# Spreading normalisation, operand differences and row-peak scaling over the steps of a block, and slicing the Pool engine's down-projection sums

A Trainium2 kernel in raw Bass, reviewed for correctness before it was run.

## The reference

~~~python
import numpy as np
import jax
import jax.numpy as jnp
def _softmax(x, axis=-1):
    return jax.nn.softmax(x, axis=axis)
def _gelu(x):
    return jax.nn.gelu(x, approximate=True)
def _silu(x):
    return jax.nn.silu(x)
def _sigmoid(x):
    return jax.nn.sigmoid(x)
def _layernorm(x, axis=-1, eps=1e-05):
    m = jnp.mean(x, axis=axis, keepdims=True)
    v = jnp.var(x, axis=axis, keepdims=True)
    return (x - m) / jnp.sqrt(v + eps)
def _scatter_add(tgt, idx, src, axis=0):
    return tgt.at[idx].add(src)
def _segment_sum(src, seg, n):
    return jax.ops.segment_sum(src, seg, n)
kernel_name = 'mk_cond_seq_d1_seqx_r2_8b4419'
def setup_inputs(seed: int=0):
    np.random.seed(seed)
    _w = jnp.asarray
    def _rec_inputs():
        import jax
        import jax.numpy as jnp
        _rk = jax.random.key(seed)
        x = -0.0003929 + 0.9999 * jax.random.normal(jax.random.fold_in(_rk, 1), (4, 1024, 512), jnp.float32)
        _lenS = 1024 - jax.random.randint(jax.random.fold_in(_rk, 7), (4,), 0, max(1, 1024 // 4) + 1, jnp.int32)
        _lenS2 = 1024 - jax.random.randint(jax.random.fold_in(_rk, 8), (4,), 0, max(1, 1024 // 4) + 1, jnp.int32)
        cond_256 = -0.0209273 + 1.04763 * jax.random.normal(jax.random.fold_in(_rk, 11), (4, 128), jnp.float32)
        return (x, cond_256)
    x, cond_256 = _rec_inputs()
    def _L0_cond_setup():
        import jax, jax.numpy as jnp
        import numpy as np
        EPS = 1e-06
        def act_quant(x):
            scale = 127.0 / jnp.clip(jnp.max(jnp.abs(x), axis=-1, keepdims=True), 1e-05, None)
            return jnp.clip(jnp.round(x * scale), -128.0, 127.0) / scale
        def weight_quant(w):
            scale = 1.0 / jnp.clip(jnp.mean(jnp.abs(w)), 1e-05, None)
            return jnp.clip(jnp.round(w * scale), -1.0, 1.0) / scale
        key = jax.random.key(seed)
        k0, k1, k2, k3, k4 = jax.random.split(key, 5)
        B, S, D, FF, C = (4, 2048, 512, 2048, 128)
        return {'x': jax.random.normal(k0, (B, S, D), jnp.float32), 'cond': jax.random.normal(k1, (B, C), jnp.float32), 'norm_w': jax.random.normal(k2, (D, C), jnp.float32) * 0.02, 'up_w': jax.random.normal(k3, (2 * FF, D), jnp.float32) * 0.02, 'down_w': jax.random.normal(k4, (D, FF), jnp.float32) * 0.02}
    _L0_cond_all = _L0_cond_setup()
    _L0_cond_in = {k: v for k, v in _L0_cond_all.items() if k in ('norm_w', 'up_w', 'down_w')}
    del _L0_cond_all
    return {'x': x, 'cond_256': cond_256, 'L0_cond_norm_w': _L0_cond_in['norm_w'], 'L0_cond_up_w': _L0_cond_in['up_w'], 'L0_cond_down_w': _L0_cond_in['down_w']}
def reference(x, cond_256, L0_cond_norm_w, L0_cond_up_w, L0_cond_down_w):
    import jax
    import jax.numpy as jnp
    def _L0_cond_ref(x, cond, norm_w, up_w, down_w):
        import jax, jax.numpy as jnp
        import numpy as np
        EPS = 1e-06
        def act_quant(x):
            scale = 127.0 / jnp.clip(jnp.max(jnp.abs(x), axis=-1, keepdims=True), 1e-05, None)
            return jnp.clip(jnp.round(x * scale), -128.0, 127.0) / scale
        def weight_quant(w):
            scale = 1.0 / jnp.clip(jnp.mean(jnp.abs(w)), 1e-05, None)
            return jnp.clip(jnp.round(w * scale), -1.0, 1.0) / scale
        scale = cond @ norm_w.T + 1.0
        ms = jnp.mean(x * x, axis=-1, keepdims=True)
        h = x * (scale[:, None, :] * jax.lax.rsqrt(ms + EPS))
        u = h @ up_w.T
        val, gate = jnp.split(u, 2, axis=-1)
        h = val * jax.nn.gelu(gate, approximate=False)
        hq = h + jax.lax.stop_gradient(act_quant(h) - h)
        wq = down_w + jax.lax.stop_gradient(weight_quant(down_w) - down_w)
        y = hq @ wq.T
        return y + x
    x = _L0_cond_ref(x, cond_256, L0_cond_norm_w, L0_cond_up_w, L0_cond_down_w)
    return x
_drawn_inputs = setup_inputs
def setup_inputs(seed=0):
    import zlib
    import numpy as np
    out = dict(_drawn_inputs(seed))
    spreads = {}
    factors = {}
    for name, (base, spread) in spreads.items():
        noise = np.random.default_rng([zlib.crc32(name.encode()), seed]).standard_normal(out[name].shape)
        drawn = base * np.exp(spread * noise) if base else spread * noise
        out[name] = jnp.asarray(drawn.astype(out[name].dtype))
    for name, factor in factors.items():
        out[name] = (out[name] * factor).astype(out[name].dtype)
    return out
~~~

## The kernel before

This version passed the check below.

Parts that the change does not touch are left out, as marked.

~~~python
import math
from contextlib import ExitStack
import concourse.bass as bass
from concourse import mybir
P = 128
Q = 32
ALU = mybir.AluOpType
ACT = mybir.ActivationFunctionType
F32 = mybir.dt.float32
I32 = mybir.dt.int32
FP16 = mybir.dt.float16
BF16 = mybir.dt.bfloat16
FP8 = mybir.dt.float8e4
AX = mybir.AxisListType
ROUND = 1.5 * 2.0 ** 23
EXPONENT = 0x7F800000
RSQRT_SEED = 0x5F3759DF
W_TOP = 2.0 ** 14
X_TOP = 2.0 ** 8
EPS = 1e-6
QMAX = 127.0
STEP16 = 2.0 ** -24
CLIP = 1e-5
# ... lines 24 to 26 left out
NOP = 7
# ... lines 28 to 36 left out
):
    T, D = x_rows.shape
    NB, _, cols = x_cols.shape
    C, B = cond_t.shape
    J = up_t.shape[0]
    KT = D // P
    TB = T // NB
    HB = TB // 2
    TT = TB // P
    WJ = 2 * KT * P
    WO = NOP * 2 * P
    WA = 4 * 2 * P
    WS = 4 * 2 * P
    WL = WA + WS
    PAD = 2 * P
    XO = NOP * 2 * HB
    PER_B = NB // B
    DC = WJ // D
    ND = J // DC
    NJ = NB * J
    LS = 4
    RS = 4
    NV = 3
    NG = 2
# ... lines 61 to 63 left out
    SUM_AT = (20, 21, 22, 23, 24, 25, 26, 27, 28, 30, 31, 32, 33, 36, 37, 38)
    SUM_PLACE = (2, 3, 0, 1) * 4
    SUM_AHEAD = (2, 2, 1) + (2,) * 10 + (4, 4, 4)
# ... lines 67 to 70 left out
    def sevens(n):
        return n - 2 * J
    def made(c):
        if c < 2:
            return (XB11, XB12, XB21, XB22)
        return (XB11, XT1, XT2, XT3, XB21, XB22, XN4)
    def made_before(c):
        return sum(len(made(k)) for k in range(c))
    def made_at(c, k):
        return made_before(c) + made(c).index(k) + 1
    Q_ORDER = [*range(2, J), 0, 1]
    Q_AT = {j: k for k, j in enumerate(Q_ORDER)}
    Q_FIRST = 3
    Q_COUNT = (2,) * 8
    D_AT = 10
    LOAD_DOWN_AT = (10, 10, 11, 11, 11, 12, 12, 14, 15, 16, 17, 17, 18, 18, 18, 19)
    LOW_DOWN_AT = (12, 13, 14, 15, 15, 16, 16, 16, 17, 17, 18, 18, 18, 19, 19, 20)
    NR = 7
    RS_DRAM = 4
    V_FIRST = 2
    def h_home(b, j):
        return J + j if j < 2 and b % 2 == 1 else j
    D_SEVEN = range(2, NB - 1)
    D_START = 11
    HD = D // 2
    NK = J // 2
    K_ORDER = [*range(1, NK), 0]
    PAIR = ((0, 2), (1, 3))
    def d_index(b):
        return b - D_SEVEN[0]
    def d_pairs(b):
        return 2 if b < NB - 2 else 1
    def d_chunk(n, since):
# ... lines 104 to 109 left out
    with ExitStack() as ctx:
        def sb(name, shape, dt):
            return ctx.enter_context(nc.sbuf_tensor(name, shape, dt))
        def sem(name):
            return ctx.enter_context(nc.semaphore(name))
        rs_dram = nc.dram_tensor("rs_dram", [NB, P * TT], F32, kind="Internal").ap()
        lo_dram = nc.dram_tensor("w_lo_dram", [J, P, WL], FP16, kind="Internal").ap()
# ... lines 117 to 183 left out
        ps_v = ctx.enter_context(nc.psum_tensor("ps_v", [P, NV, TB], F32))
        ps_g = ctx.enter_context(nc.psum_tensor("ps_g", [P, NG, TB], F32))
        ps_y = ctx.enter_context(nc.psum_tensor("ps_y", [P, 2, TB], F32))
        ps_m = ctx.enter_context(nc.psum_tensor("ps_m", [P, TB], F32))
# ... lines 188 to 268 left out
        y_done = sem("y_done")
        RS_STEPS = 11
        PEAK_STEPS = 11
        def by_vector(b):
            return V_FIRST <= b < NB - 1
        def scaled_before(b):
            return sum(1 for k in range(b) if not by_vector(k))
        def dequants(b):
            return sum(TT if by_vector(k) else 1 for k in range(b + 1))
        def spread_rs_at(c):
            return {1: 6, 2: J - 1}.get(c, (c - 1) * J)
        def rsqrt_at(c):
            return {1: 5, 2: 14, 3: J + 14, 4: 2 * J + 13}.get(c, (c - 2) * J + 11)
        def rs_away(c):
            return 1 if c == RS_DRAM else 2
        def squares_at(c, i):
            return {1: 1, 2: 9, 3: J - 1, 4: 2 * J + 9}.get(c, (c - 2) * J + 6) + i
        def xs_tile(c, i):
            return (c - 2) * TT + i - 2
        def y_tile(c, i):
            return c * TT + i
        def operand(k):
            return {
                XB11: xt[:, 0:2, 0:HB],
                XB12: xt[:, 0:2, HB:TB],
                XT1: ta[:],
                XT2: tb[:],
                XT3: xt[:, 0:2, HB:TB],
                XB21: xt[:, 2:4, 0:HB],
                XB22: xt[:, 2:4, HB:TB],
                XN4: ta[:],
            }[k]
        def x_part(parts, c, k):
# ... lines 302 to 323 left out
        def _(sp):
# ... lines 325 to 361 left out
            def load_xs(c, i):
# ... lines 363 to 365 left out
                if c > RS_DRAM and i < 2:
                    sp.wait_ge(xn_ready, c * KT)
                if c == 4 and i < 2:
                    stored, count = sum_store(J - 2 + t % 2)
# ... lines 370 to 374 left out
            def load_rs(c):
                sp.wait_ge(rs_stored, 16 * (c - RS_DRAM + 1))
                sp.dma_start(xs[:, 0, :], rs_dram[c].unsqueeze(0).to_broadcast([P, P * TT])).then_inc(rs_loaded, 16)
            def load_late(k):
# ... lines 379 to 495 left out
        def _(pe):
            met = set()
            def product(n, op, xop, bank, half, start=False):
                b, j = divmod(n, J)
                if (b, xop) not in met:
# ... lines 501 to 511 left out
                return last
            def plain(n, op, xops, bank, start=False):
                b, j = divmod(n, J)
                for xop in xops:
# ... lines 516 to 548 left out
            def direct_second(n):
                if n >= 1:
                    plain(n, OA12, (XB21, XB22), ps_g[:, n % NG, :]).then_inc(gate_ready, 1)
                    plain(n, OA22, (XB21, XB22), ps_v[:, n % NV, :]).then_inc(val_ready, 1)
                else:
                    product(n, OA12, XB21, ps_g[:, n % NG, :], 0)
                    product(n, OA22, XB21, ps_v[:, n % NV, :], 0)
                    product(n, OA12, XB22, ps_g[:, n % NG, :], 1).then_inc(gate_ready, 1)
                    product(n, OA22, XB22, ps_v[:, n % NV, :], 1).then_inc(val_ready, 1)
            def first_pair(n):
                pe.wait_ge(lo_loaded[n % LS], 16 * ((n - J) // LS + 1))
# ... lines 560 to 564 left out
                product(n, OA11, XB11, bank, 0, start=True)
                product(n, OS1, XT1, bank, 1).then_inc(pair_ready, 1)
            def second(n):
                pe.wait_ge(pair_copied, 2 * (sevens(n) + 1))
                product(n, OS2, XT2, ps_v[:, n % NV, :], 0).then_inc(u2_ready, 1)
            def third(n):
                pe.wait_ge(g_seeded, sevens(n) + 1)
                product(n, OS3, XT3, ps_v[:, n % NV, :], 0).then_inc(u3_ready, 1)
            def gates(n):
                bank = ps_g[:, n % NG, :]
                product(n, OA12, XB21, bank, 0)
                product(n, OS4, XB22, bank, 1).then_inc(gate_ready, 1)
            def fourth(n):
                pe.wait_ge(v2_ready, sevens(n) + 1)
                product(n, OA22, XN4, ps_v[:, n % NV, :], 0).then_inc(val_ready, 1)
            def turn(k, column):
                return pe.transpose(ps_y[:, 1, k * P:(k + 1) * P], column.to_broadcast([P, P]), ident[:])
# ... lines 582 to 590 left out
            def spread_rs(c):
                pe.wait_ge(rs_ready, c + 1)
                if c >= 1:
                    pe.wait_ge(xn_ready, c * KT)
                if c >= 3:
                    pe.wait_ge(q_ready, (c - 2) * J)
# ... lines 597 to 599 left out
            def turn_max(b):
                pe.wait_ge(h_max_ready, (b + 1) * J)
                pe.wait_ge(xn_ready, min(b + 3, RS_DRAM) * KT)
                pe.wait_ge(q_ready, b * J)
                for i in range(TT):
                    last = pe.transpose(ps_m[:, i * P:(i + 1) * P], h_max[:, i * P:(i + 1) * P], ident[:])
                last.then_inc(max_rows, 1)
            def spread_scale(b):
# ... lines 608 to 610 left out
                last.then_inc(scale_rows, 1)
            def down(b, i, part=range(J)):
                r = y_row(b, i)
                if i == 0:
# ... lines 615 to 617 left out
                if y_tile(b, i) >= 2:
                    pe.wait_ge(y_done, y_tile(b, i) - 1)
                for j in part:
                    last = pe.matmul(ps_y[:, i % 2, :], q[:, j * TB + r * P:j * TB + (r + 1) * P],
                                     dw[:, j * D:(j + 1) * D], start=(j == 0), stop=(j == J - 1))
                if part[-1] == J - 1:
                    last.then_inc(y_ready, 1)
            def d_product(to, left, right, start=False):
                for k in range(NK):
                    last = pe.matmul(to, left[:, k, :], right[:, k, :], start=start and k == 0, stop=k == NK - 1,
                                     skip_group_check=True)
                return last
            def d_low(half):
                return ps_y[:, 0, half * HD:(half + 1) * HD]
            def d_high(half):
                return ps_y[:, 1, half * HD:(half + 1) * HD]
            def d_pair(b, p):
                x = d_index(b)
                if x == 0 and p == 0:
                    pe.wait_ge(dt_step, 4)
                pe.wait_ge(ds_step, 3 * NK * (x + 1))
                pe.wait_ge(y_done, b * TT + 2 * p)
                d_product(d_low(0), q_parts[:, :, 0, 0, p, :], d_b[:, :, 0, 0, :], start=True)
                d_product(d_low(1), d_s1[:, p], d_t[:, 0]).then_inc(dp_ready, 1)
            def d_second(b, p):
                pe.wait_ge(dp_copied, 2 * (2 * d_index(b) + p + 1))
                d_product(d_low(0), d_s2[:, p], d_t[:, 1]).then_inc(du2_ready, 1)
            def d_third(b, p):
                pe.wait_ge(dg_seeded, 2 * d_index(b) + p + 1)
                d_product(d_low(0), q_parts[:, :, 0, 1, p, :], d_t[:, 2]).then_inc(du3_ready, 1)
            def d_gates(b, p):
                d_product(d_high(0), q_parts[:, :, 1, 0, p, :], d_b[:, :, 1, 0, :])
                pe.wait_ge(ds4_ready, 2 * d_index(b) + p + 1)
                d_product(d_high(1), q_parts[:, :, 0, 0, p, :], d_b[:, :, 1, 1, :]).then_inc(y_ready, 1)
            def d_fourth(b, p):
                pe.wait_ge(dv2_ready, 2 * d_index(b) + p + 1)
                d_product(d_low(0), q_parts[:, :, 1, 1, p, :], d_t[:, 3]).then_inc(y_ready, 1)
            pe.wait_ge(consts_loaded, 32)
            for kt in range(KT):
                last = pe.matmul(ps_y[:, 0, kt * B:(kt + 1) * B], norm_sb[:, kt * P:(kt + 1) * P], cond_sb,
                                 start=True, stop=True)
            last.then_inc(cs_matmul, 1)
            pe.wait_ge(ident_ready, 3)
            pe.wait_ge(cs_peak, 1)
            turn(2, peak[:, 2:3]).then_inc(cs_rows, 1)
# ... lines 663 to 668 left out
            keep_busy(12)
            pe.wait_ge(xn_ready, 1)
            keep_busy(10)
            pe.wait_ge(xn_ready, 2)
            keep_busy(10)
            pe.wait_ge(x_hi_ready, 1)
# ... lines 675 to 745 left out
        def _(act):
# ... lines 747 to 753 left out
            def d_copies(b, p):
                act.wait_ge(dp_ready, 2 * d_index(b) + p + 1)
                act.copy(ps_y[:, 1, 0:HD], ps_y[:, 0, 0:HD]).then_inc(dp_copied, 1)
                act.copy(d_copy[p], ps_y[:, 0, HD:D]).then_inc(dp_copied, 1)
# ... lines 758 to 788 left out
            def order_rs(c):
                act.wait_ge(rs_loaded, 16 * (c - RS_DRAM + 1))
                act.copy(xs[:, 1, :].rearrange("p (i q) -> p i q", i=TT),
                         xs[:, 0, :].rearrange("p (q i) -> p i q", i=TT)).then_inc(rs_rows, 1)
            def high(c, k):
                if k in (XB11, XB12):
                    act.wait_ge(xn_ready, c * KT + 2)
                elif k in (XB21, XB22):
                    act.wait_ge(xn_ready, c * KT + 4)
                else:
                    act.wait_ge(t_ready, (c - 2) * 4 + {XT1: 1, XT2: 2, XT3: 3, XN4: 4}[k])
                if c >= 2:
                    act.wait_ge(val_ready, (c - 1) * J)
# ... lines 802 to 812 left out
            def sum_high(k):
                act.wait_ge(s_step, 4 * (k + 1))
                act.wait_ge(val_ready, J + min(k + 2, J))
                act.activation(w_hi[:, wb(k) + WA - PAD:wb(k) + WO].rearrange("p (a n) -> p a n", a=2), sum_raw(k), ACT.Copy,
                               scale=w_scale[:, k:k + 1]).then_inc(ws_hi_ready, 1)
# ... lines 818 to 823 left out
            def low_down(k):
                act.wait_ge(d_pass, 2 * k + 2)
                act.activation(dw[:, k * D:(k + 1) * D], down_raw[k % NR], ACT.Copy, bias=-ROUND,
                               saturate=False).then_inc(dw_ready, 1)
            square(0, 0)
            square(0, 1)
# ... lines 830 to 837 left out
            for n in range(NJ + 2):
# ... lines 839 to 853 left out
                    gelu(n - 1)
                if b == 0:
                    if j == 9:
                        high(1, XB11)
                        high(1, XB12)
                    if j == 10:
                        high(1, XB21)
                        high(1, XB22)
                for k in range(J):
                    if n == SUM_AT[k]:
                        sum_high(k)
                if 1 <= b < NB - 1:
                    if j == 2:
                        high(b + 1, XB11)
                        high(b + 1, XT1)
                    if j == (2 if b < 3 else 5):
                        high(b + 1, XT2)
                    if j == (2 if b < 3 else 8):
                        high(b + 1, XT3)
                    if j == (3 if b < 3 else 9):
                        high(b + 1, XB21)
                        high(b + 1, XB22)
                    if j == (3 if b < 3 else 11):
                        high(b + 1, XN4)
                for c in range(1, NB):
                    for i in range(TT):
                        if n == squares_at(c, i):
                            square(c, i)
                for c in range(RS_DRAM, NB):
                    if n == rsqrt_at(c) + rs_away(c) + 2:
                        order_rs(c)
                if 2 <= n < 2 + ND:
                    sum_down(n - 2)
                for k in range(J):
                    if n == LOW_DOWN_AT[k]:
                        low_down(k)
        @block.gpsimd
        def _(pool):
            pool.memset(ident[:], 0.0).then_inc(ident_ready, 1)
            pool.wait_ge(ident_ready, 1)
            pool.affine_select(out=ident[:], in_=ident[:], compare_op=ALU.not_equal, fill=1.0, base=0,
                               pattern=[[-1, P]], channel_multiplier=1).then_inc(ident_ready, 1)
            pool.wait_ge(ident_ready, 2)
            pool.tensor_copy(ident_top, ident[:]).then_inc(ident_ready, 1)
            def sum_weights(k):
# ... lines 899 to 901 left out
                pool.wait_ge(s_step, 4 * k + 1)
                pool.tensor_tensor(a21, a11, a21, ALU.subtract).then_inc(s_step, 1)
                pool.wait_ge(s_step, 4 * k + 2)
                pool.tensor_tensor(a11, a22, a11, ALU.subtract).then_inc(s_step, 1)
                pool.wait_ge(s_step, 4 * k + 3)
                pool.tensor_tensor(a12, a12, a11, ALU.subtract).then_inc(s_step, 1)
            def weight_clamp(j):
                pool.wait_ge(w_peak, j + 1)
                if j >= 2:
                    pool.wait_ge(w_rows, j - 1)
                pool.tensor_scalar(peak_top[:, j % 2:j % 2 + 1], peak[:, j % 2:j % 2 + 1], 2.0 ** -100, 2.0 ** 110,
                                   ALU.max, ALU.min).then_inc(w_clamped, 1)
            def weight_unscale(j):
                pool.wait_ge(w_scaled, j + 1)
# ... lines 916 to 921 left out
            def quantize_down(k):
                part = down_raw[k % NR]
                pool.wait_ge(down_loaded[k % NR], (k // NR + 1) * 16)
                pool.tensor_scalar(part, part, d_scale[:], ROUND, ALU.mult, ALU.add).then_inc(d_pass, 1)
                pool.wait_ge(d_pass, 2 * k + 1)
                pool.tensor_scalar(part, part, ROUND + 1.0, ROUND - 1.0, ALU.min, ALU.max).then_inc(d_pass, 1)
            def low_first(k):
                pool.wait_ge(x_hi_ready, made_at(0, k))
                pool.wait_ge(x_lo_ready, made_at(0, k) - 1)
                pool.tensor_tensor(x_part(x_lo, 0, k), operand(k), x_part(x_hi, 0, k),
                                   ALU.subtract).then_inc(x_lo_ready, 1)
            weight_clamp(0)
            weight_unscale(0)
            low_first(XB12)
            weight_clamp(1)
            low_first(XB22)
            for n in range(J):
                if n + 1 < J:
                    weight_unscale(n + 1)
                if n + 2 < J:
                    weight_clamp(n + 2)
                if n == D_AT + 1:
                    pool.wait_ge(d_scale_ready, 1)
                if D_AT + 1 <= n:
                    quantize_down(n - D_AT - 1)
            for k in range(J - D_AT - 1, J):
                quantize_down(k)
            for k in range(J):
                sum_weights(k)
            def down_terms():
                b11, b12, b21, b22 = [d_b[:, :, i // 2, i % 2, :] for i in range(4)]
                pool.wait_ge(ws_ready, J)
                pool.tensor_tensor(d_t[:, 0], b12, b11, ALU.subtract, saturate=False).then_inc(dt_step, 1)
                pool.wait_ge(dt_step, 1)
                pool.tensor_tensor(d_t[:, 1], b22, d_t[:, 0], ALU.subtract, saturate=False).then_inc(dt_step, 1)
                pool.tensor_tensor(d_t[:, 2], b22, b12, ALU.subtract, saturate=False).then_inc(dt_step, 1)
                pool.wait_ge(dt_step, 2)
                pool.tensor_tensor(d_t[:, 3], b21, d_t[:, 1], ALU.subtract, saturate=False).then_inc(dt_step, 1)
            def sum_tokens(b, k):
                x = d_index(b)
                base = 3 * (NK * x + K_ORDER.index(k))
                r = d_pairs(b)
                a11, a21, a22 = [q_parts[:, k, o, half, 0:r] for o, half in ((0, 0), (0, 1), (1, 1))]
                pool.wait_ge(q_ready, b * J + Q_AT[2 * k + 1] + 1)
                if x >= 1:
                    pool.wait_ge(dv2_ready, 2 * x)
                pool.tensor_tensor(d_s1[:, 0:r, k, :], a21, a22, ALU.add).then_inc(ds_step, 1)
                pool.wait_ge(ds_step, base + 1)
                pool.tensor_tensor(a21, a11, a21, ALU.subtract).then_inc(ds_step, 1)
                pool.tensor_tensor(d_s2[:, 0:r, k, :], d_s1[:, 0:r, k, :], a11, ALU.subtract).then_inc(ds_step, 1)
            def sum_last(b, p):
                x = d_index(b)
                pool.wait_ge(dp_ready, 2 * x + p + 1)
                pool.wait_ge(ds_step, 3 * NK * (x + 1))
                pool.tensor_tensor(q_parts[:, :, 0, 0, p, :], q_parts[:, :, 1, 0, p, :], d_s2[:, p],
                                   ALU.subtract).then_inc(ds4_ready, 1)
            down_terms()
            for b in D_SEVEN:
                for k in K_ORDER:
                    sum_tokens(b, k)
                for p in range(d_pairs(b)):
                    sum_last(b, p)
        @block.vector
        def _(dve):
            def power_of_two(slot, step, count, top, scale):
                a, p = peak_all[:, slot:slot + 1], p2[:, slot:slot + 1]
                dve.wait_ge(step, count)
                dve.tensor_scalar(p.bitcast(I32), a.bitcast(I32), EXPONENT, None, ALU.bitwise_and).then_inc(step, 1)
# ... lines 990 to 1000 left out
            def weight_low(j):
# ... lines 1002 to 1006 left out
                dve.scalar_tensor_tensor(out=w_lo[:, (j % LS) * WL:(j % LS) * WL + WA], in0=raw[j % RS],
                                         scalar=w_scale[:, j:j + 1], in1=w_hi[:, wb(j) - PAD:wb(j) - PAD + WA],
                                         op0=ALU.mult, op1=ALU.subtract).then_inc(w_ready, 1)
            def sum_low(k):
                dve.wait_ge(ws_hi_ready, k + 1)
# ... lines 1012 to 1015 left out
                dve.scalar_tensor_tensor(out=sum_tile(k).rearrange("p (a n) -> p a n", a=2), in0=sum_raw(k),
                                         scalar=w_scale[:, k:k + 1],
                                         in1=w_hi[:, wb(k) + WA - PAD:wb(k) + WO].rearrange("p (a n) -> p a n", a=2),
                                         op0=ALU.mult, op1=ALU.subtract).then_inc(ws_ready, 1)
            def rsqrt(c):
                base = c * RS_STEPS
# ... lines 1022 to 1027 left out
                dve.tensor_scalar(ms[:], sumsq[:], 1.0 / D, EPS, ALU.mult, ALU.add).then_inc(rs_step, 1)
                dve.wait_ge(rs_step, base + 1)
                dve.tensor_scalar(rs_t[:].bitcast(I32), ms[:].bitcast(I32), 1, None,
                                  ALU.logical_shift_right).then_inc(rs_step, 1)
                dve.wait_ge(rs_step, base + 2)
                dve.tensor_scalar(rs[:].bitcast(I32), rs_t[:].bitcast(I32), -1.0, float(RSQRT_SEED),
                                  ALU.mult, ALU.add).then_inc(rs_step, 1)
                dve.wait_ge(rs_step, base + 3)
                for k in range(3):
                    dve.tensor_tensor(rs_t[:], rs[:], rs[:], ALU.mult).then_inc(rs_step, 1)
                    dve.wait_ge(rs_step, base + 3 * k + 4)
                    dve.scalar_tensor_tensor(out=rs_t[:], in0=rs_t[:], scalar=-0.5, in1=ms[:],
                                             op0=ALU.mult, op1=ALU.mult).then_inc(rs_step, 1)
                    dve.wait_ge(rs_step, base + 3 * k + 5)
                    last = dve.scalar_tensor_tensor(out=rs[:], in0=rs_t[:], scalar=1.5, in1=rs[:],
                                                    op0=ALU.add, op1=ALU.mult)
                    if k < 2:
                        last.then_inc(rs_step, 1)
                        dve.wait_ge(rs_step, base + 3 * k + 6)
                    else:
                        last.then_inc(rs_ready, 1)
            def norm(c, kt):
                dve.wait_ge(rs_rows, c + 1)
                dve.wait_ge(xt_loaded, (c + 1) * 16)
                at = kt * B + c // PER_B
                rows = ps_m[:] if c < RS_DRAM else xs[:, 1, :]
                dve.scalar_tensor_tensor(out=xt[:, kt, :], in0=xt[:, kt, :], scalar=cs[:, at:at + 1], in1=rows,
                                         op0=ALU.mult, op1=ALU.mult).then_inc(xn_ready, 1)
            def difference(c, k):
                before = (c - 2) * 4
                if k == XT1:
                    dve.wait_ge(xn_ready, c * KT + 2)
                    if by_vector(c - 2):
                        dve.wait_ge(peak_step, (c - 2 - V_FIRST) * PEAK_STEPS + 1)
                    dve.tensor_tensor(ta[:], xt[:, 0:2, HB:TB], xt[:, 0:2, 0:HB], ALU.subtract).then_inc(t_ready, 1)
                elif k == XT2:
                    dve.wait_ge(xn_ready, c * KT + 4)
                    dve.wait_ge(t_ready, before + 1)
                    if by_vector(c - 2):
                        dve.wait_ge(scale_rows, c - 1)
                    dve.tensor_tensor(tb[:], xt[:, 2:4, HB:TB], ta[:], ALU.subtract).then_inc(t_ready, 1)
                elif k == XT3:
                    dve.wait_ge(t_ready, before + 1)
                    dve.tensor_tensor(xt[:, 0:2, HB:TB], xt[:, 2:4, HB:TB], xt[:, 0:2, HB:TB],
                                      ALU.subtract).then_inc(t_ready, 1)
                else:
                    dve.wait_ge(t_ready, before + 2)
                    dve.wait_ge(x_lo_ready, made_at(c, XT1))
                    dve.tensor_tensor(ta[:], xt[:, 2:4, 0:HB], tb[:], ALU.subtract).then_inc(t_ready, 1)
            def low(c, k):
                dve.wait_ge(x_hi_ready, made_at(c, k))
                if (c, k) == (0, XB21):
                    dve.wait_ge(x_lo_ready, made_at(0, XB12))
                dve.tensor_tensor(x_part(x_lo, c, k), operand(k), x_part(x_hi, c, k),
                                  ALU.subtract).then_inc(x_lo_ready, 1)
            def seed_gate(n):
                dve.wait_ge(u2_ready, sevens(n) + 1)
# ... lines 1085 to 1108 left out
                    dve.tensor_copy(h_max[:], g[:, n % 3, :]).then_inc(h_max_ready, 1)
                else:
                    dve.wait_ge(h_max_ready, n)
                    dve.tensor_tensor(h_max[:], g[:, n % 3, :], h_max[:], ALU.max).then_inc(h_max_ready, 1)
            def turn_peaks(b):
                dve.wait_ge(h_max_ready, (b + 1) * J)
                dve.wait_ge(x_hi_ready, made_before(b + 1))
                dve.wait_ge(x_lo_ready, made_before(b + 1))
                dve.transpose(turned, h_max[:]).then_inc(max_rows, 1)
                dve.wait_ge(max_rows, b + 1)
                dve.tensor_reduce(peak_rows[:, 0, :], turned.rearrange("p (t n) -> p t n", n=Q), AX.X,
                                  ALU.max).then_inc(peak_step, 1)
            def spread_peaks(b):
                base = (b - V_FIRST) * PEAK_STEPS
                dve.wait_ge(peak_step, base + 1)
                for k in range(1, TT):
                    dve.tensor_copy(peak_rows[0:Q, k, :], peak_rows[k * Q:(k + 1) * Q, 0, :]).then_inc(peak_step, 1)
                dve.wait_ge(peak_step, base + 4)
                dve.wait_ge(dequant_ready, dequants(b - 1))
                dve.tensor_reduce(row_peak[0:Q, :], peak_rows[0:Q].rearrange("p k t -> p t k"), AX.X,
                                  ALU.max).then_inc(peak_step, 1)
                dve.wait_ge(peak_step, base + 5)
                dve.tensor_scalar(row_peak[0:Q, :], row_peak[0:Q, :], CLIP * STEP16, None, ALU.max).then_inc(peak_step, 1)
                dve.wait_ge(peak_step, base + 6)
                dve.reciprocal(row_inv, row_peak[0:Q, :]).then_inc(peak_step, 1)
                dve.wait_ge(peak_step, base + 7)
                dve.wait_ge(scale_rows, b)
                dve.tensor_scalar(scale_all[0:Q, :], row_inv, QMAX * STEP16, None, ALU.mult).then_inc(peak_step, 1)
                dve.wait_ge(peak_step, base + 8)
                for k in range(1, TT):
                    dve.tensor_copy(scale_all[k * Q:(k + 1) * Q, :], scale_all[0:Q, :]).then_inc(peak_step, 1)
                dve.wait_ge(peak_step, base + 11)
                dve.wait_ge(xn_ready, min(b + 3, NB) * KT)
                dve.wait_ge(q_ready, b * J)
                dve.transpose(ps_m[:], scale_all.unsqueeze(2).to_broadcast([P, TB // Q, Q])).then_inc(scale_rows, 1)
            def row_scales(b):
                base = 3 * scaled_before(b)
                dve.wait_ge(max_rows, b + 1)
                dve.tensor_reduce(row_max, ps_m[:].rearrange("p (i n) -> p i n", i=TT), AX.X,
                                  ALU.max).then_inc(row_step, 1)
                dve.wait_ge(row_step, base + 1)
                dve.tensor_scalar(row_max, row_max, CLIP * STEP16, None, ALU.max).then_inc(row_step, 1)
                dve.wait_ge(row_step, base + 2)
                dve.reciprocal(row_rec, row_max).then_inc(row_step, 1)
                dve.wait_ge(row_step, base + 3)
                dve.tensor_scalar(row_scale, row_rec, QMAX * STEP16, None, ALU.mult).then_inc(scale_ready, 1)
            def row_dequant(b):
# ... lines 1156 to 1185 left out
            def d_seed(b, p):
                dve.wait_ge(du2_ready, 2 * d_index(b) + p + 1)
                dve.tensor_tensor(ps_y[:, 1, HD:D], ps_y[:, 0, 0:HD], d_copy[p], ALU.add).then_inc(dg_seeded, 1)
            def d_second_low(b, p):
                dve.wait_ge(du3_ready, 2 * d_index(b) + p + 1)
                dve.tensor_tensor(ps_y[:, 0, HD:D], ps_y[:, 0, 0:HD], d_copy[p], ALU.add).then_inc(dv2_ready, 1)
            dve.wait_ge(cs_matmul, 1)
            dve.tensor_scalar(cs_raw, ps_y[:, 0, 0:KT * B], 1.0, None, ALU.add).then_inc(cs_step, 1)
            dve.wait_ge(cs_step, 1)
            dve.tensor_reduce(peak[:, 2:3], cs_raw, AX.X, ALU.max, apply_absolute_value=True).then_inc(cs_peak, 1)
# ... lines 1196 to 1198 left out
            dve.tensor_scalar(peak_all[:, 2:3], peak_all[:, 2:3], 2.0 ** -100, 2.0 ** 110, ALU.max,
                              ALU.min).then_inc(cs_step, 1)
            power_of_two(2, cs_step, 3, X_TOP, cs_scale[:]).then_inc(cs_scaled, 1)
            dve.tensor_scalar(cs_unscale[:], p2[:, 2:3], 1.0 / (W_TOP * X_TOP), None, ALU.mult).then_inc(cs_step, 1)
# ... lines 1203 to 1220 left out
            for n in range(NJ + 2):
# ... lines 1222 to 1258 left out
                for c, p in d_chunk(n, 3):
                    residual(c, 2 * p, ps_y[:, 1, :])
                if n < NJ and in_seven(n):
                    seed_gate(n)
                for c, p in d_chunk(n, 1):
                    d_seed(c, p)
                for c, p in d_chunk(n, 2):
                    d_second_low(c, p)
                for c, p in d_chunk(n, 3):
                    residual(c, 2 * p + 1, ps_y[:, 0, :])
                if 1 <= b < NB and j == 2 and by_vector(b - 1):
                    spread_peaks(b - 1)
                if n == D_AT + 1:
                    dve.wait_ge(d_rows, 1)
                    dve.tensor_copy(d_one[:], ps_y[:, 0, 0:1]).then_inc(d_step, 1)
                    dve.wait_ge(d_step, 1)
                    dve.tensor_scalar(ps_y[:, 0, 0:P], ps_y[:, 0, 0:P], d_one[:], None,
                                      ALU.subtract).then_inc(d_step, 1)
                    dve.wait_ge(d_step, 2)
                    dve.tensor_reduce(d_total[:], ps_y[:, 0, 0:P], AX.X, ALU.add).then_inc(d_step, 1)
                    dve.wait_ge(d_step, 3)
                    dve.scalar_tensor_tensor(out=d_total[:], in0=d_one[:], scalar=float(P), in1=d_total[:],
                                             op0=ALU.mult, op1=ALU.add).then_inc(d_step, 1)
                    dve.wait_ge(d_step, 4)
                    dve.tensor_scalar(d_mean[:], d_total[:], 1.0 / (J * P * D), CLIP, ALU.mult,
                                      ALU.max).then_inc(d_step, 1)
                    dve.wait_ge(d_step, 5)
                    dve.reciprocal(d_scale[:], d_mean[:]).then_inc(d_scale_ready, 1)
                if 1 <= b < NB and j == 5:
                    row_dequant(b - 1)
                if 1 <= b < NB - 1:
                    if j == (0 if b == 1 else 1):
                        for kt in range(KT):
                            norm(b + 1, kt)
                for k in range(J):
                    if n == SUM_AT[k]:
                        sum_low(k)
                if 1 <= b < NB and j == 1 and by_vector(b - 1):
                    turn_peaks(b - 1)
                if 1 <= b < NB - 1:
                    if j == 2:
                        difference(b + 1, XT1)
                    if j == (2 if b < 3 else 4):
                        difference(b + 1, XT2)
                        low(b + 1, XB11)
                    if j == (2 if b < 3 else 7):
                        difference(b + 1, XT3)
                        low(b + 1, XT1)
                    if j == (2 if b < 3 else 10):
                        difference(b + 1, XN4)
                    if j == 15:
                        for k in (XT2, XT3, XB21, XB22, XN4):
                            low(b + 1, k)
                for c in range(1, NB):
                    if n == rsqrt_at(c):
                        rsqrt(c)
            row_scales(NB - 1)
            row_dequant(NB - 1)
            for j in range(J):
                quantized(NB - 1, j, q_last)
            residual(NB - 2, 2, ps_y[:, 0, :])
            residual(NB - 2, 3, ps_y[:, 1, :])
            for i in range(TT - 1):
                residual(NB - 1, i, ps_v[:, i, :])
            dve.wait_ge(late_loaded[5], 16)
# ... lines 1324 to 1329 left out
def kernel(x, cond_256, L0_cond_norm_w, L0_cond_up_w, L0_cond_down_w):
# ... lines 1331 to 1337 left out
    FF = down.shape[1]
    TB, KT, J = 512, D // 128, FF // 128
# ... lines 1340 to 1350 left out
    for name, a in laid.items():
        a = _np.ascontiguousarray(a)
        arrays[f"in_{name}_dram"] = a
        args.append(nc.dram_tensor(f"in_{name}_dram", a.shape, _mybir.dt.from_np(a.dtype), kind="ExternalInput").ap())
    args.append(nc.dram_tensor("out_0_dram", rows.shape, _mybir.dt.float32, kind="ExternalOutput").ap())
# ... lines 1356 to 1359 left out
~~~

## The change

From block 3 on, the four normalisations, the four differences and the high and low splits of the next chunk are spread over many steps through the tables `NORM_AT`, `T_AT`, `HIGH_AT` and `LOW_AT`. Squares, reciprocal roots and the reordering of the row scales move later to match. The peak work is cut into `gather_peaks` and `spread_peaks`, and the dequantisation of Vector-scaled chunks moves to step 11. The Pool engine's `down_terms` and `sum_last` are issued in slices along k, with the semaphore counts scaled accordingly.

~~~diff
--- before.py
+++ after.py
@@ -87,8 +87,13 @@
     LOW_DOWN_AT = (12, 13, 14, 15, 15, 16, 16, 16, 17, 17, 18, 18, 18, 19, 19, 20)
     NR = 7
     RS_DRAM = 4
     V_FIRST = 2
+    NORM_AT = (3, 4, 6, 7)
+    T_AT = {XT1: 5, XT2: 8, XT3: 11, XN4: 11}
+    HIGH_AT = {XB11: 5, XT1: 6, XT2: 9, XT3: 12, XB21: 12, XB22: 12, XN4: 12}
+    LOW_AT = {XB11: 9, XT1: 10, XT2: 12, XT3: 13, XB21: 13, XB22: 14, XN4: 15}
+    HIGH_EARLY = {XB11: 2, XT1: 2, XT2: 2, XT3: 2, XB21: 3, XB22: 3, XN4: 3}
     def h_home(b, j):
         return J + j if j < 2 and b % 2 == 1 else j
     D_SEVEN = range(2, NB - 1)
     D_START = 11
@@ -277,13 +282,13 @@
             return sum(TT if by_vector(k) else 1 for k in range(b + 1))
         def spread_rs_at(c):
             return {1: 6, 2: J - 1}.get(c, (c - 1) * J)
         def rsqrt_at(c):
-            return {1: 5, 2: 14, 3: J + 14, 4: 2 * J + 13}.get(c, (c - 2) * J + 11)
+            return {1: 5, 2: 14, 3: J + 14}.get(c, (c - 2) * J + 14)
         def rs_away(c):
-            return 1 if c == RS_DRAM else 2
+            return 2
         def squares_at(c, i):
-            return {1: 1, 2: 9, 3: J - 1, 4: 2 * J + 9}.get(c, (c - 2) * J + 6) + i
+            return {1: 1, 2: 9, 3: J - 1}.get(c, (c - 2) * J + 9) + i
         def xs_tile(c, i):
             return (c - 2) * TT + i - 2
         def y_tile(c, i):
             return c * TT + i
@@ -633,9 +638,9 @@
                 return ps_y[:, 1, half * HD:(half + 1) * HD]
             def d_pair(b, p):
                 x = d_index(b)
                 if x == 0 and p == 0:
-                    pe.wait_ge(dt_step, 4)
+                    pe.wait_ge(dt_step, 4 * NK)
                 pe.wait_ge(ds_step, 3 * NK * (x + 1))
                 pe.wait_ge(y_done, b * TT + 2 * p)
                 d_product(d_low(0), q_parts[:, :, 0, 0, p, :], d_b[:, :, 0, 0, :], start=True)
                 d_product(d_low(1), d_s1[:, p], d_t[:, 0]).then_inc(dp_ready, 1)
@@ -646,9 +651,9 @@
                 pe.wait_ge(dg_seeded, 2 * d_index(b) + p + 1)
                 d_product(d_low(0), q_parts[:, :, 0, 1, p, :], d_t[:, 2]).then_inc(du3_ready, 1)
             def d_gates(b, p):
                 d_product(d_high(0), q_parts[:, :, 1, 0, p, :], d_b[:, :, 1, 0, :])
-                pe.wait_ge(ds4_ready, 2 * d_index(b) + p + 1)
+                pe.wait_ge(ds4_ready, (2 * d_index(b) + p + 1) * NK // 2)
                 d_product(d_high(1), q_parts[:, :, 0, 0, p, :], d_b[:, :, 1, 1, :]).then_inc(y_ready, 1)
             def d_fourth(b, p):
                 pe.wait_ge(dv2_ready, 2 * d_index(b) + p + 1)
                 d_product(d_low(0), q_parts[:, :, 1, 1, p, :], d_t[:, 3]).then_inc(y_ready, 1)
@@ -862,20 +867,11 @@
                 for k in range(J):
                     if n == SUM_AT[k]:
                         sum_high(k)
                 if 1 <= b < NB - 1:
-                    if j == 2:
-                        high(b + 1, XB11)
-                        high(b + 1, XT1)
-                    if j == (2 if b < 3 else 5):
-                        high(b + 1, XT2)
-                    if j == (2 if b < 3 else 8):
-                        high(b + 1, XT3)
-                    if j == (3 if b < 3 else 9):
-                        high(b + 1, XB21)
-                        high(b + 1, XB22)
-                    if j == (3 if b < 3 else 11):
-                        high(b + 1, XN4)
+                    for k in made(b + 1):
+                        if j == (HIGH_EARLY if b < 3 else HIGH_AT)[k]:
+                            high(b + 1, k)
                 for c in range(1, NB):
                     for i in range(TT):
                         if n == squares_at(c, i):
                             square(c, i)
@@ -948,16 +944,19 @@
                 quantize_down(k)
             for k in range(J):
                 sum_weights(k)
             def down_terms():
-                b11, b12, b21, b22 = [d_b[:, :, i // 2, i % 2, :] for i in range(4)]
                 pool.wait_ge(ws_ready, J)
-                pool.tensor_tensor(d_t[:, 0], b12, b11, ALU.subtract, saturate=False).then_inc(dt_step, 1)
-                pool.wait_ge(dt_step, 1)
-                pool.tensor_tensor(d_t[:, 1], b22, d_t[:, 0], ALU.subtract, saturate=False).then_inc(dt_step, 1)
-                pool.tensor_tensor(d_t[:, 2], b22, b12, ALU.subtract, saturate=False).then_inc(dt_step, 1)
-                pool.wait_ge(dt_step, 2)
-                pool.tensor_tensor(d_t[:, 3], b21, d_t[:, 1], ALU.subtract, saturate=False).then_inc(dt_step, 1)
+                for k in range(NK):
+                    part = slice(k, k + 1)
+                    b11, b12, b21, b22 = [d_b[:, part, i // 2, i % 2, :] for i in range(4)]
+                    t1, t2, t3, t4 = [d_t[:, i, part] for i in range(4)]
+                    pool.tensor_tensor(t1, b12, b11, ALU.subtract, saturate=False).then_inc(dt_step, 1)
+                    pool.wait_ge(dt_step, 4 * k + 1)
+                    pool.tensor_tensor(t2, b22, t1, ALU.subtract, saturate=False).then_inc(dt_step, 1)
+                    pool.tensor_tensor(t3, b22, b12, ALU.subtract, saturate=False).then_inc(dt_step, 1)
+                    pool.wait_ge(dt_step, 4 * k + 2)
+                    pool.tensor_tensor(t4, b21, t2, ALU.subtract, saturate=False).then_inc(dt_step, 1)
             def sum_tokens(b, k):
                 x = d_index(b)
                 base = 3 * (NK * x + K_ORDER.index(k))
                 r = d_pairs(b)
@@ -972,10 +971,11 @@
             def sum_last(b, p):
                 x = d_index(b)
                 pool.wait_ge(dp_ready, 2 * x + p + 1)
                 pool.wait_ge(ds_step, 3 * NK * (x + 1))
-                pool.tensor_tensor(q_parts[:, :, 0, 0, p, :], q_parts[:, :, 1, 0, p, :], d_s2[:, p],
-                                   ALU.subtract).then_inc(ds4_ready, 1)
+                for k in range(0, NK, 2):
+                    pool.tensor_tensor(q_parts[:, k:k + 2, 0, 0, p, :], q_parts[:, k:k + 2, 1, 0, p, :], d_s2[:, p, k:k + 2],
+                                       ALU.subtract).then_inc(ds4_ready, 1)
             down_terms()
             for b in D_SEVEN:
                 for k in K_ORDER:
                     sum_tokens(b, k)
@@ -1117,9 +1117,9 @@
                 dve.transpose(turned, h_max[:]).then_inc(max_rows, 1)
                 dve.wait_ge(max_rows, b + 1)
                 dve.tensor_reduce(peak_rows[:, 0, :], turned.rearrange("p (t n) -> p t n", n=Q), AX.X,
                                   ALU.max).then_inc(peak_step, 1)
-            def spread_peaks(b):
+            def gather_peaks(b):
                 base = (b - V_FIRST) * PEAK_STEPS
                 dve.wait_ge(peak_step, base + 1)
                 for k in range(1, TT):
                     dve.tensor_copy(peak_rows[0:Q, k, :], peak_rows[k * Q:(k + 1) * Q, 0, :]).then_inc(peak_step, 1)
@@ -1133,13 +1133,15 @@
                 dve.reciprocal(row_inv, row_peak[0:Q, :]).then_inc(peak_step, 1)
                 dve.wait_ge(peak_step, base + 7)
                 dve.wait_ge(scale_rows, b)
                 dve.tensor_scalar(scale_all[0:Q, :], row_inv, QMAX * STEP16, None, ALU.mult).then_inc(peak_step, 1)
+            def spread_peaks(b):
+                base = (b - V_FIRST) * PEAK_STEPS
                 dve.wait_ge(peak_step, base + 8)
                 for k in range(1, TT):
                     dve.tensor_copy(scale_all[k * Q:(k + 1) * Q, :], scale_all[0:Q, :]).then_inc(peak_step, 1)
                 dve.wait_ge(peak_step, base + 11)
-                dve.wait_ge(xn_ready, min(b + 3, NB) * KT)
+                dve.wait_ge(xn_ready, RS_DRAM * KT)
                 dve.wait_ge(q_ready, b * J)
                 dve.transpose(ps_m[:], scale_all.unsqueeze(2).to_broadcast([P, TB // Q, Q])).then_inc(scale_rows, 1)
             def row_scales(b):
                 base = 3 * scaled_before(b)
@@ -1267,8 +1269,10 @@
                 for c, p in d_chunk(n, 3):
                     residual(c, 2 * p + 1, ps_y[:, 0, :])
                 if 1 <= b < NB and j == 2 and by_vector(b - 1):
                     spread_peaks(b - 1)
+                if 3 <= b < NB - 1 and j in NORM_AT:
+                    norm(b + 1, NORM_AT.index(j))
                 if n == D_AT + 1:
                     dve.wait_ge(d_rows, 1)
                     dve.tensor_copy(d_one[:], ps_y[:, 0, 0:1]).then_inc(d_step, 1)
                     dve.wait_ge(d_step, 1)
@@ -1283,32 +1287,37 @@
                     dve.tensor_scalar(d_mean[:], d_total[:], 1.0 / (J * P * D), CLIP, ALU.mult,
                                       ALU.max).then_inc(d_step, 1)
                     dve.wait_ge(d_step, 5)
                     dve.reciprocal(d_scale[:], d_mean[:]).then_inc(d_scale_ready, 1)
-                if 1 <= b < NB and j == 5:
+                if 1 <= b < NB and j == (11 if by_vector(b - 1) else 5):
                     row_dequant(b - 1)
-                if 1 <= b < NB - 1:
-                    if j == (0 if b == 1 else 1):
-                        for kt in range(KT):
-                            norm(b + 1, kt)
+                if 1 <= b < 3 and j == b - 1:
+                    for kt in range(KT):
+                        norm(b + 1, kt)
                 for k in range(J):
                     if n == SUM_AT[k]:
                         sum_low(k)
                 if 1 <= b < NB and j == 1 and by_vector(b - 1):
                     turn_peaks(b - 1)
-                if 1 <= b < NB - 1:
+                if 1 <= b < NB and j == 1 and by_vector(b - 1):
+                    gather_peaks(b - 1)
+                if 1 <= b < 3:
                     if j == 2:
                         difference(b + 1, XT1)
-                    if j == (2 if b < 3 else 4):
                         difference(b + 1, XT2)
                         low(b + 1, XB11)
-                    if j == (2 if b < 3 else 7):
                         difference(b + 1, XT3)
                         low(b + 1, XT1)
-                    if j == (2 if b < 3 else 10):
                         difference(b + 1, XN4)
                     if j == 15:
                         for k in (XT2, XT3, XB21, XB22, XN4):
+                            low(b + 1, k)
+                if 3 <= b < NB - 1:
+                    for k in (XT1, XT2, XT3, XN4):
+                        if j == T_AT[k]:
+                            difference(b + 1, k)
+                    for k in made(b + 1):
+                        if j == LOW_AT[k]:
                             low(b + 1, k)
                 for c in range(1, NB):
                     if n == rsqrt_at(c):
                         rsqrt(c)
~~~

## The check

The check is the build for the chip, then a run in the instruction-level simulator with its race detector on. The run must end, and the outputs must be finite and agree with the reference within bounds. The ways it can end:

A. it passes
B. a data race: two accesses to the same memory (SBUF, PSUM or DRAM) that nothing orders, a PSUM bank conflict among them
C. a semaphore race: a wait that different increments can meet, or an increment or clear that is not ordered with a wait and can change what the wait sees
D. deadlock or hang: instructions wait on each other for ever, whether the build finds the cycle, the simulator stops, or the run times out
E. NaN or inf turns up in an output or on the way
F. wrong values: finite, but they differ from the reference by more than the check allows
G. a read of memory that was never written or still holds another tile's data, or an access out of bounds
H. the build refuses the kernel: no space, an operand or instruction that the hardware rules do not allow, or a check of the builder such as low-precision accumulation
I. the chip stops the program with an error

## The review, before the run

Sizes used: NB=8, J=16, KT=4, NK=8, TT=4. `by_vector` holds for chunks 2 to 6, and block b prepares chunk c=b+1.

**Norm to difference, blocks 3 to 6.** Norms run at j=3,4,6,7.
- XT1 at 5 needs `xn_ready` c*KT+2, from j=3,4.
- XT2 at 8 needs c*KT+4, from j=6,7.
- XT3 at 11 overwrites `xt[:, 0:2, HB:TB]` after `t_ready` before+1. XT2 has already waited for all four norms on the same queue.
- XN4 at 11 needs `x_lo_ready` at XT1, and that low runs at 10.
- Difference order is still XT1, XT2, XT3, XN4, so the `t_ready` numbers hold.

**High and low order.** `made_at` assumes the order of `made(c)`.
- HIGH_AT gives 5,6,9,12,12,12,12 and LOW_AT gives 9,10,12,13,13,14,15. Both are non-decreasing in that order and are looped over `made(b + 1)`.
- Each high follows its `t_ready` or `xn_ready` source by at least one step, and each low follows its high.
- HIGH_EARLY reproduces the old placement for blocks 1 and 2.

**Row scales through DRAM.** Take c=5.
- Squares run at n=57..60, `rsqrt` at 62, `order_rs` at 66 (block 4, j=2) and the first norm at 67.
- For c=4, squares run at 41..44, `rsqrt` at 46, `order_rs` at 50 and the norm at 51.
- `xs[:, 1, :]` is reloaded only after `sp.wait_ge(xn_ready, c * KT)`.

**SP queue order, the least certain place.** `load_xs(5, 0)` waits for the norm at n=55 and feeds the square at 57, a gap of 2 steps where it was 5.
- If SP issued this load ahead of the low-weight load that step 55 needs, the queues would lock. The issuing lines are not shown.
- `t % 2` implies two xs slots. `load_xs(c, 2)` then already depends on `square(c, 0)`, also two steps before its own square, and that ordering passed. The new gap should be tolerated if all i share one lead.

**Peaks and `ps_m`.**
- `spread_peaks` now waits `RS_DRAM * KT` = 16. Among the norms, only those with c<4 read `ps_m`, so 16 is exact. The old count would have waited for norms issued later on the same queue.
- `peak_step` goes 1 in turn, 2 to 8 in gather and 9 to 11 in spread, so base+8 and base+11 are right.
- The wait in `gather_peaks` on `dequants(b - 1)` is met by the previous block's `row_dequant` at j=11 (j=5 for chunk 1).
- XT1's and XT2's waits on `peak_step` and `scale_rows` suggest that `turned` and `scale_all` share `ta` and `tb`. Their writes at j=1 follow the last lows of the previous block, as before.

**Dequantisation at j=11.** D_START is 11 and residuals come three steps later, so at 14 or after. `row_peak` is not rewritten before the next block's gather. Chunks 0 and 1 stay at j=5.

**Pool `down_terms`.** Before `wait_ge(dt_step, 4 * k + 1)` exactly 4k+1 increments have been issued. The 4k+2 wait has one later increment behind it on the same engine, as the old code did. The total is 32, which matches `4 * NK`. Slices are `[P, 1, HD]` on both sides.

**Pool `sum_last`.** Four increments come per pair, and the wait is `(2x+p+1)*8//2`. For the last chunk, x=4 and p=0, that is 36 = 32+4. Shapes are `[P, 2, 128]`, and `dp_ready` still protects the PE's first read of the slot.

**x buffers.** `high` still waits `val_ready` (c-1)*J, which protects the double buffer. Low follows high.

**Numerics.** The arithmetic is the same; only the slicing and the timing changed.

Chances: A 0.79, B 0.05, C 0.02, D 0.08, E 0.01, F 0.02, G 0.01, H 0.02, I 0.00.

Forecast: A

## The result

The version passed the check. It also gave the right result on a Trainium2 chip.

## An earlier try

An earlier version of this change deadlocked:

~~~text
DeadlockException: Deadlock detected!
simulate(): machine quiescent with 52 timeline(s) still parked — deadlock:
  core 0 I-1497: parked on DeviceAcquire { device: Engine { engine: PE, component: WAIT_STAGE }, role: OTHER, parts: DeviceParts { mask: 65535, mode: 0 } }
  core 0 I-1497: parked on SemWait { wait: SyncWait { sync_type: semaphore, id: 191, ant_name: Some("g_ready"), wait_mode: sem_ge_imm, wait_value: Some(20), wait_reg: None }, receive_overhead_ns: 29 }
  core 0 I-1498: parked on DeviceAcquire { device: Engine { engine: PE, component: WAIT_STAGE }, role: OTHER, parts: DeviceParts { mask: 65535, mode: 0 } }
  core 0 I-1499: parked on DeviceAcquire { device: Engine { engine: PE, component: WAIT_STAGE }, role: OTHER, parts: DeviceParts { mask: 65535, mode: 0 } }
  core 0 I-1500: parked on DeviceAcquire { device: Engine { engine: PE, component: WAIT_STAGE }, role: OTHER, parts: DeviceParts { mask: 65535, mode: 0 } }
  core 0 I-1501: parked on DeviceAcquire { device: Engine { engine: PE, component: WAIT_STAGE }, role: OTHER, parts: DeviceParts { mask: 65535, mode: 0 } }
[cut]
~~~

From that version to this one:

~~~diff
--- before.py
+++ after.py
@@ -1301,19 +1301,18 @@
                 if 1 <= b < NB and j == 1 and by_vector(b - 1):
                     gather_peaks(b - 1)
                 if 1 <= b < 3:
                     if j == 2:
                         difference(b + 1, XT1)
                         difference(b + 1, XT2)
                         low(b + 1, XB11)
                         difference(b + 1, XT3)
                         low(b + 1, XT1)
-                    if j == 10:
                         difference(b + 1, XN4)
                     if j == 15:
                         for k in (XT2, XT3, XB21, XB22, XN4):
                             low(b + 1, k)
                 if 3 <= b < NB - 1:
                     for k in (XT1, XT2, XT3, XN4):
                         if j == T_AT[k]:
                             difference(b + 1, k)
                     for k in made(b + 1):
~~~

## Which parts matter

Each of these was run through the same check:

- the change without its part at lines 637 to 650 (from `pe.wait_ge(dt_step, 4)`) of the kernel before: failed with a data race ("RaceCondition: Single-core race (core 0) / READ(q) without proper synchronization with prior op WRITE(q) which is Pool instruction #212, but this READ is only synchronized with Pool instructions through #211. / Prior Instruction I-9209 :  PL TensorTensor out=[dt.float16@q_set+2048:[[8192, 128], [1024, 2], [1, 128]]] in=[dt.float16@q_set+2560:[[8192, 128], [1024, 2], [1, 128]], dt.float16@sums_set+2304:[[4096, 128], [1, 256]]] op=AluOpType.subtract  update:S[ds4_ready]++1")
- the change without its part at lines 866 to 977 (from `if j == 2:`) of the kernel before: deadlocked ("DeadlockException: Deadlock detected! / simulate(): machine quiescent with 41 timeline(s) still parked — deadlock: /   core 0 I-10460: parked on SemWait { wait: SyncWait { sync_type: semaphore, id: 193, ant_name: Some("h_abs_ready"), wait_mode: sem_ge_imm, wait_value: Some(50), wait_reg: None }, receive_overhead_ns: 11 }")
- the change without its part at lines 1141 to 1271 (from `dve.wait_ge(xn_ready, min(b + 3, NB) * KT)`) of the kernel before: deadlocked ("DeadlockException: Deadlock detected! / simulate(): machine quiescent with 30 timeline(s) still parked — deadlock: /   core 0 I-10514: parked on SemWait { wait: SyncWait { sync_type: semaphore, id: 179, ant_name: Some("xn_ready"), wait_mode: sem_ge_imm, wait_value: Some(20), wait_reg: None }, receive_overhead_ns: 11 }")

## Why

Counts below use NB=8, J=16, KT=4, NK=8, and n = 16·b + j.

**Differences against high splits, blocks 1 and 2.** The earlier try decides this.
- Scalar issues `high(2, XN4)` at `HIGH_EARLY` step 3, n=19, and waits for `t_ready` 4.
- The fourth increment is `difference(b + 1, XN4)`. The earlier try kept it under `if j == 10:`, so Vector issued it at n=26.
- Scalar stops in step 19, after `gelu(18)`. The PE entry waits for `g_ready` 20, which fits one increment per gelu. The body of `gelu` is left out, as are the Vector lines that need later tiles before step 26.
- With the line at j=2, Vector issues XT1, XT2, low XB11, XT3, low XT1, XN4. Scalar issues its highs in `made` order, so the printed waits between these two lists point backward.

**Later blocks.** The tables keep producers first:
- norms at 3,4,6,7;
- differences at 5,8,11,11;
- highs from 5, lows from 9.

XN4 overwrites `ta` at 11, after low XT1 at 10, under `dve.wait_ge(x_lo_ready, made_at(c, XT1))`.

The run without lines 866 to 977 restores `high(4, XB11)` at n=50, waiting for `xn_ready` 18. `order_rs(4)` falls at 46+2+2=50 as well, but later in that Scalar step. `norm(4, 0)` waits for `rs_rows` 5, whose increment for chunk 4 comes from `order_rs(4)`. That closes a cycle, and it fits the deadlock. The same omission also leaves only 4 `dt_step` increments against a PE wait of 32, a second sufficient cause, and one `ds4_ready` increment per pair against waits counted at four per pair, a third. The printed `h_abs_ready` 50 entry does not separate them, because the lines that use that semaphore are left out.

**`spread_peaks` and `ps_m`.** `dve.wait_ge(xn_ready, RS_DRAM * KT)` asks for 16, already reached in block 2. The old count for chunk 2 is min(5,8)·4=20, asked at n=50. The norms that bring it to 20 are at n=51 to 55 on the same queue. Among the norms, only those with c < 4 read `ps_m`, so 16 loses no protection against a norm's read. The run without lines 1141 to 1271 parks on `xn_ready` 20. It also drops the new norm call, so 20 is never reached at all; either half would hang it.

**Pool slices.** `sum_last` gives four increments per pair, and PE waits for `(2 * d_index(b) + p + 1) * NK // 2`. With the old wait the value is 1 for the first pair. The race report names a write with two steps of 1024 at `q_set+2048`, which is k=2, p=0: the second of four slices, just past the one the wait covers. The other half of that omission, `dt_step` 4 in place of 32, was not run alone. PE also waits there for `ds_step`, raised by later Pool work, and the report does not name `d_t`.

**Row scales.** `load_xs` for c=5 waits for `xn_ready` 20, now reached at n=55, and squares for c=5 start at 57. At the old start, 54, Scalar would ask for a tile whose load waits for the step 55 norm. That slip was not run, nor were the `rsqrt_at` and `rs_away` moves separately.

**Not settled.** The SP issue order and the exact residual steps lie in left-out lines; only the pass covers them.

## On a chip

The result on the chip was right. A simulator pass by itself leaves open whether real timing meets the same orderings; the Trainium skill's GPSIMD page says that consecutive Pool instructions are not a barrier between its cores, and the code puts waits such as `pool.wait_ge(dt_step, 4 * k + 1)` between dependent instructions of one slice.

## The review in hindsight

The forecast was right. Two of its counts have omission runs behind them: "The old count would have waited for norms issued later on the same queue", and the scaling of the `ds4_ready` wait, which the review gave as 36 = 32+4 for the last chunk and the race report tests at the first pair. The run without lines 1141 to 1271 mixes the first with a missing norm call, so it supports that count without isolating it.

There is one real gap. The line "HIGH_EARLY reproduces the old placement for blocks 1 and 2" closed that region by looking at Scalar alone. The Vector side was rewritten in another hunk of the same change, and the earlier try failed exactly there. Pairing `HIGH_EARLY[XN4]` = 3 with the step of `difference(b + 1, XN4)` would have closed it; this version has it at 2, so the conclusion was sound but the review does not mention one half of the pair.

The SP queue was named as the least certain place. It held, and the printed lines could not close it further.

## What to carry to other kernels

When a step schedule is rewritten, pair every wait on one in-order engine with the step and the position inside the step of its increment on the other; one line left at a later step was enough for a deadlock here. When work moves later on a queue, recheck every wait earlier on that queue that counted on it, as with `xn_ready` in `spread_peaks`. When one instruction is cut into slices that each increment, recount every wait on its semaphore: the unscaled `ds4_ready` wait covered only the first slice of the first pair, and the read of the second slice was reported as a race.
